# A change to a kernel

A Trainium2 kernel in raw Bass. Each change is traced through the code before it is run; then its result is given, and at the end why.

## The inputs

The reference program's inputs, by name, type and shape:

~~~text
L0_attn_x: float32 [4, 512, 128]
L0_attn_wq: float32 [1024, 128]
L0_attn_bq: float32 [1024]
L0_attn_wk: float32 [1024, 128]
L0_attn_bk: float32 [1024]
L0_attn_wv: float32 [1024, 128]
L0_attn_bv: float32 [1024]
L0_attn_wo: float32 [128, 1024]
L0_attn_bo: float32 [128]
L0_ffn_keys: float32 [16, 128]
L0_ffn_w1: float32 [16, 512, 128]
L0_ffn_b1: float32 [16, 512]
L0_ffn_w2: float32 [16, 128, 512]
L0_ffn_b2: float32 [16, 128]
L0_ffn_rw: float32 [16, 128]
L0_ffn_rb: float32 [16]
L0_c: float32 [4, 128]
L0_wmod: float32 [128, 768]
~~~

## The kernel

This version passes the check below. Parts that the changes do not touch are left out, as marked.

~~~python
import concourse.bass as bass
from concourse import mybir
from contextlib import ExitStack
B, S, E = 4, 512, 128
H, DH = 16, 64
HP = H * DH // 128
TOK = B * S
QT = S // 128
NX, F, TOPK = 16, 512, 4
FT = F // 128
UNITS = HP * B
STEPS = UNITS * QT
WS = 16.0
SCORE_SCALE = DH ** -0.5
INV = 256.0
# ... lines 16 to 18 left out
ROUND = float(3 * 2 ** 22)
PHASES = [17, 16, 46]
FROM = [0, 17, 33]
BLOCKS = sum(PHASES)
FIRST_HALF = FROM[2] + 47 - PHASES[0]
PAGES = S * B // 128
REGION = (PAGES + 1) * 128
# ... lines 26 to 32 stand in the diff
def slot_a(u, i):
    b, hp = divmod(u, HP)
    if i == 0:
# ... lines 36 to 84 left out
def adaln_block(nc, x, c_t, wmod, w_qkv, b_qk, bv_t, wo_t, bo_rows, keys_t, rw_t, rb_row, w12, b2,
                cos_sin, future, identity, tri, numbers, blank, dummies, out):
    f32, f16, bf16, u32 = mybir.dt.float32, mybir.dt.float16, mybir.dt.bfloat16, mybir.dt.uint32
    ALU = mybir.AluOpType
    ACT = mybir.ActivationFunctionType
    AX = mybir.AxisListType
    ds = bass.ds
    JOBS, JOB_AT, JOB_DONE = middle_counts()
    with ExitStack() as ctx:
        def sb(name, shape, dt=f32):
            return ctx.enter_context(nc.sbuf_tensor(name, shape, dt))
        def sem(name):
            return ctx.enter_context(nc.semaphore(name))
        b2_flat = nc.dram_tensor("b2_flat", (2, NX, E), f16).ap()
        xg = nc.dram_tensor("xg", (NX * REGION + PHASES[2] * 128, ROW // 2), u32).ap()
        xg_pages = xg.rearrange("(n p) e -> n p e", p=128)
        yk = nc.dram_tensor("yk", (ROWS + SPARE * 128, E), f32).ap()
# ... lines 102 to 112 left out
        def early(cols, dt=f32):
# ... lines 114 to 118 left out
        future_raw = early(128)
# ... lines 120 to 129 left out
        ident = sb("ident", [128, 128])
        ident_b = sb("ident_b", [128, 128], bf16)
        future_b = sb("future_b", [128, 128], bf16)
        rope = sb("rope", [128, 2, S])
        bqk = sb("bqk", [128, 2, HP])
# ... lines 135 to 149 left out
        back_row = tmp[:, 0, QT * TOPK * NX:QT * (TOPK + 1) * NX].rearrange("p (t x) -> p t x", t=QT)
# ... lines 151 to 162 left out
        ident_h = sb("ident_h", [128, 128], f16)
# ... lines 164 to 182 left out
        taken = sb("taken", [128, QT, NX], f16)
        taken_sum = sb("taken_sum", [128, NX], f16)
        prior = sb("prior", [128, B, NX], f16)
# ... lines 186 to 194 left out
        ceil_half = sb("ceil_half", [128, NX])
        done_by = sb("done_by", [128, 2, NX])
# ... lines 197 to 213 stand in the diff
        w1_all = [raw_wide[0][:, :], raw_wide[1][:, :], stage[:, :]]
        w1_now = [part[:, 0:F].bitcast(f16).rearrange("p (q f) -> p q f", q=2) for part in w1_all]
        b1_now = [part[:, F:REC1] for part in w1_all]
        w2_now = [rot_s[0], rot_s[1], p_sb[QT - 1][0], p_sb[QT - 1][1]]
        y_all = vo[1][:, :, :, :].rearrange("p g i d -> p (g i d)")
        y_sb = [y_all[:, n * E:(n + 1) * E] for n in range(YR)]
        ot_all = ot[:, :, :].rearrange("p n s -> p (n s)")
        g_f32 = [qk[:, n // 2, n % 2, :] for n in range(GR)]
# ... lines 222 to 224 left out
        bank = [ctx.enter_context(nc.psum_tensor(f"bank{n}", [128, 512], f32)) for n in range(2)]
# ... lines 226 to 229 left out
        ld_c, ld_wm, ld_k, ld_b, ld_bv = sem("ld_c"), sem("ld_wm"), sem("ld_k"), sem("ld_b"), sem("ld_bv")
        ld_wv, ld_wqk, ld_wo = sem("ld_wv"), sem("ld_wqk"), sem("ld_wo")
        ld_x = [sem(f"ld_x{b}") for b in range(B)]
        consts, cleared, bias_scaled, masks_here = (sem(n) for n in (
            "consts", "cleared", "bias_scaled", "masks_here"))
        silu_e, silu_v, mod_mm, mod_ev, wide_mm, wide_ev = (sem(n) for n in (
            "silu_e", "silu_v", "mod_mm", "mod_ev", "wide_mm", "wide_ev"))
        split_hi, split_lo, dve_own, pool_own = sem("split_hi"), sem("split_lo"), sem("dve_own"), sem("pool_own")
        ln_var, ln_rstd, ln_xn, ln_tr, ln_f32, ln_hi, ln_lo = (sem(n) for n in (
            "ln_var", "ln_rstd", "ln_xn", "ln_tr", "ln_f32", "ln_hi", "ln_lo"))
        v0_mm, v0_a, v0_v = sem("v0_mm"), sem("v0_a"), sem("v0_v")
        bv_here, gates_kept = sem("bv_here"), sem("gates_kept")
        mid_ready, mid_free = sem("mid_ready"), sem("mid_free")
        swapped = [sem(f"swapped{m}") for m in range(2)]
        sin_done, cos_done, rot_sum, qk_hi_done, qk_lo_done = (sem(n) for n in (
            "sin_done", "cos_done", "rot_sum", "qk_hi_done", "qk_lo_done"))
        score_mm, maxed, exp_done, pt_mm, pt_a, pt_b, pv_mm, o_inv, o_ev, inverted, inv_high = (sem(n) for n in (
            "score_mm", "maxed", "exp_done", "pt_mm", "pt_a", "pt_b", "pv_mm", "o_inv", "o_ev", "inverted", "inv_high"))
        fw_ld, fw_hi, fw_lo, fw2_ld = sem("fw_ld"), sem("fw_hi"), sem("fw_lo"), sem("fw2_ld")
        half_sum, gated, added = sem("half_sum"), sem("gated"), sem("added")
        tok_norm, tok_scaled, tok_ready, row_hi, row_lo = sem("tok_norm"), sem("tok_scaled"), sem("tok_ready"), sem("row_hi"), sem("row_lo")
        keys_done, shifted, top_exp, w4_ready, taken_ready, slots_ready, owner_ready, found_ready = (sem(n) for n in (
            "keys_done", "shifted", "top_exp", "w4_ready", "taken_ready", "slots_ready", "owner_ready", "found_ready"))
# ... lines 253 to 259 stand in the diff
        given = [sem(f"given{n}") for n in range(YR)]
        picked = [sem(f"picked{n}") for n in range(2 * QT)]
        fin, fin_pool, stored = [sem(f"fin{g}") for g in range(2)], sem("fin_pool"), sem("stored")
# ... lines 263 to 270 left out
        def early_parts_used(engine):
# ... lines 272 to 275 left out
            engine.wait_ge(masks_here, 3)
        block = ctx.enter_context(nc.Block())
        @block.sync
        def _(sp):
# ... lines 280 to 284 left out
            sp.dma_start(ident[:, :], identity).then_inc(ld_wm, 16)
            sp.dma_start(wm, wmod.rearrange("p (m e) -> p m e", m=6)).then_inc(ld_wm, 16)
            sp.dma_start(w_raw[:, 0:2048], w_qkv[:, 0:2048]).then_inc(ld_wqk, 16)
            sp.dma_start(rope[:, :, :], cos_sin).then_inc(ld_b, 16)
            sp.dma_start(bqk[:, :, :], b_qk).then_inc(ld_b, 16)
            sp.dma_start(w_raw[:, 2048:3072], w_qkv[:, 2048:3072]).then_inc(ld_wv, 16)
            sp.dma_start(future_raw, future).then_inc(ld_b, 16)
# ... lines 292 to 331 left out
            sp.wait_ge(o_ev, 3 * HP)
            sp.dma_start(b2_rows, b2_flat.rearrange("n x e -> (n x) e")).then_inc(b2_here, 16)
# ... lines 334 to 351 stand in the diff
            def load_rows(half, n):
                if n == 0:
                    for s in range(YR):
                        sp.wait_ge(given[s], 16 * len(range(s, (FIRST_HALF, BLOCKS)[half], YR)))
                if half and n < 2 * QT - BY_POOL:
                    sp.wait_ge(fin[0], n + 1)
                elif half:
                    sp.wait_ge(fin[0], n + 1)
                sp.dma_start(y_sel[n], yk[(half * 2 * QT + n) * 512:(half * 2 * QT + n + 1) * 512, :].rearrange("(p k) e -> p k e", k=TOPK)).then_inc(picked[n], 16)
# ... lines 361 to 384 left out
        def _(pe):
            mm = nc.tensor.matmul
            def three(dst, a_hi, a_lo, b_hi, b_lo):
                mm(dst, a_hi, b_hi, start=True, stop=False)
                mm(dst, a_hi, b_lo, start=False, stop=False)
                return mm(dst, a_lo, b_hi, start=False, stop=True)
# ... lines 391 to 396 left out
            pe.wait_ge(ld_wm, 32)
# ... lines 398 to 409 left out
            def project(u, m):
# ... lines 411 to 417 left out
                cols = slice(hp * 128, hp * 128 + 128)
                three(bank[0][:, :], w_hi[:, m, cols], w_lo[:, m, cols], h_hi(b), h_lo(b)).then_inc(mid_ready, 1)
            def v_product(b, k, dst):
                t, part = divmod(k, 2)
                toks = slice(t * 128, (t + 1) * 128)
                cols = slice(part * 512, part * 512 + 512)
                return three(dst, h_hi(b)[:, toks], h_lo(b)[:, toks], w_hi[:, 2, cols], w_lo[:, 2, cols])
            def first_values(k):
                if k == 0:
                    pe.wait_ge(split_lo, 3)
                if 2 <= k < 6:
                    pe.wait_ge(wide_ev, k - 1)
                if k == 1:
                    pe.wait_ge(ln_f32, 1)
                if k == 7:
                    pe.wait_ge(v0_a, 1)
                v_product(0, k, bank[(7, 5, 1, 2, 3, 4, 6, 7)[k]][:, :]).then_inc(v0_mm, 1)
# ... lines 435 to 440 left out
            def job_on_pe(job):
# ... lines 442 to 472 left out
                elif kind == "wo":
                    b, part = job[1:]
                    heads = range(part * 4, part * 4 + 4)
                    pe.wait_ge(o_ev, b * HP + part * 4 + 4)
# ... lines 477 to 508 left out
            def scores(u, i):
# ... lines 510 to 512 left out
                if g >= 2:
                    pe.wait_ge(exp_done, 2 * g - 2)
                elif g == 0:
                    pe.wait_ge(v0_a, 4)
                    pe.wait_ge(v0_v, 4)
                    pe.wait_ge(masks_here, 3)
# ... lines 519 to 526 left out
            def transposes(g):
                i = g % QT
                for a in range(2):
                    pe.wait_ge(exp_done, g * 2 + a + 1)
# ... lines 531 to 538 left out
            def values(u):
                b, hp = divmod(u, HP)
                pe.wait_ge(pt_a, (u + 1) * QT)
                pe.wait_ge(pt_b, copies_by_dve((u + 1) * QT))
                if u:
                    pe.wait_ge(o_ev, u)
# ... lines 545 to 547 left out
                    pe.wait_ge(mid_free, JOB_DONE[("v", b, 7)])
                for j in range(QT):
                    for a in range(2):
# ... lines 551 to 566 stand in the diff
                if J >= 2:
                    pe.wait_ge(y_ev, J - 1)
                else:
                    pe.wait_ge((pt_a, pt_b)[J], (STEPS, copies_by_dve(STEPS))[J])
                if J in FROM:
                    pe.wait_ge(mid_free, JOB_DONE[("table", FROM.index(J))])
                if J == 0:
                    pe.wait_ge(b2_here, 16)
                pe.wait_ge(gelu_done, J * FT + FT)
                dst = bank[2 + J % 2][:, 0:E]
                mm(dst, hot[:, J:J + 1].broadcast_to([2 * NX, 128]), b2_rows, start=True, stop=False)
                for f in range(FT):
                    cols = slice(f * 128, (f + 1) * 128)
                    last = mm(dst, g_f32[J % GR][:, cols], w2_now[J % W2R][:, cols], start=False, stop=f == FT - 1)
                last.then_inc(down_mm, 1)
            for g in range(STEPS + QT):
                u, i = divmod(g, QT)
                if u < UNITS:
                    scores(u, i)
                    if slot_a(u, i):
# ... lines 587 to 594 stand in the diff
                    transposes(g - LAG)
# ... lines 596 to 608 stand in the diff
            act.wait_ge(ld_c, 16)
            A(c_tmp[:, :], c_col[:, :], ACT.Exp, scale=-1.0).then_inc(silu_e, 1)
            def split_qkv(m):
                act.wait_ge((ld_wqk, ld_wqk, ld_wv)[m], 16)
                A(w_hi[:, m, :], w_raw[:, m * 1024:(m + 1) * 1024], ACT.Copy, scale=WS).then_inc(split_hi, 1)
            def ln_round(b):
# ... lines 615 to 618 left out
                A(h_hi(b), h_f32, ACT.Copy).then_inc(ln_hi, 1)
            def unscale(u, m):
# ... lines 621 to 623 left out
                elif n == 0:
                    act.wait_ge(bias_scaled, 1)
                act.wait_ge(mid_ready, JOB_AT[("qk"[m], u)])
                A(raw[m][:, :], bank[0][:, :], ACT.Identity, bias=bqk[:, m, u % HP:u % HP + 1],
                  scale=(-SCORE_SCALE / WS, 1.0 / WS)[m]).then_inc(mid_free, 1)
            def v_out(b, k, src):
                t, part = divmod(k, 2)
                return vo[b % 2][:, part * 4:part * 4 + 4, t, :], src.rearrange("p (g d) -> p g d", g=4)
# ... lines 632 to 639 stand in the diff
                A(gate[:, :, :], bank[1 + n][:, :].rearrange("p (b e) -> p b e", b=B), ACT.Copy).then_inc(wide_ev, 1)
            def first_values(k):
                act.wait_ge(v0_mm, k + 1)
                dst, src = v_out(0, k, bank[(7, 5, 1, 2, 3, 4, 6, 7)[k]][:, :])
                A(dst, src, ACT.Copy, scale=1.0 / WS).then_inc(v0_a, 1)
            act.wait_ge(consts, 1)
            act.wait_ge(wide_mm, 4)
            A(scale_b[:, :, :], bank[3][:, :].rearrange("p (b e) -> p b e", b=B), ACT.Identity, bias=ones[:, 0:1]).then_inc(wide_ev, 1)
            A(shift_b[:, :, :], bank[4][:, :].rearrange("p (b e) -> p b e", b=B), ACT.Copy).then_inc(wide_ev, 1)
            first_values(0)
            first_values(2)
            unscale(1, 0)
            first_values(4)
            unscale(1, 1)
            first_values(6)
            def exps(u, i):
# ... lines 656 to 659 left out
                for a in range(2):
                    k = 2 * i + a
                    A(p_sb[i][a][:, 0:n], pair[i % 2][:, a, 0:n], ACT.Exp, bias=row_max[u % 2][:, k:k + 1], scale=-1.0,
                      accum_out=row_sum[u % 2][:, k:k + 1]).then_inc(exp_done, 1)
            def evacuate(g):
                i = g % QT
                act.wait_ge(pt_mm, g * 2 + (2 if i == 0 else 1))
                if i == 0:
                    A(pt_all[:, :, 0, :], turned[:, :, 0:128], ACT.Copy).then_inc(pt_a, 1)
                    return
                A(pt_sb[0][:, i:4 * i + 1:3, :], bank[2][:, 0:(i + 1) * 128].rearrange("p (j k) -> p j k", k=128), ACT.Copy).then_inc(pt_a, 1)
            def job_on_act(job):
# ... lines 672 to 674 left out
                elif kind == "n":
                    act.wait_ge(mid_ready, JOB_AT[job])
                    A(ot[:, job[1] % 4, :], bank[0][:, :], ACT.Copy).then_inc(mid_free, 1)
                elif kind == "v" and job[2] < 5:
                    act.wait_ge(mid_ready, JOB_AT[job])
                    dst, src = v_out(job[1], job[2], bank[0][:, :])
                    A(dst, src, ACT.Copy, scale=1.0 / WS).then_inc(mid_free, 1)
                elif kind == "ln2":
                    act.wait_ge(mid_ready, JOB_AT[job])
                    act.wait_ge(ln_lo, min(B, job[1] + 3))
                    A(h_f32, bank[0][:, :], ACT.Copy).then_inc(mid_free, 1)
                    A(mid[:, :], bank[0][:, :], ACT.Square).then_inc(mid_free, 1)
            def row_round(b):
                act.wait_ge(tok_ready, b + 1)
                A(rows_of(b)[:, :, 0:E], tok_f32, ACT.Copy).then_inc(row_hi, 1)
            def top_exps(b):
                act.wait_ge(shifted, b + 1)
                A(w4[:, b, :, :], w4[:, b, :, :], ACT.Exp).then_inc(top_exp, 1)
            def expert_high(e):
# ... lines 694 to 696 left out
                A(fw[:, e, 0:F], stage[:, 0:F], ACT.Copy, scale=WS).then_inc(fw_hi, 1)
            def gelu(J):
                if J == 0:
                    act.wait_ge(score_mm, STEPS)
                if J >= GR:
                    act.wait_ge(down_mm, J - GR + 1)
# ... lines 703 to 718 stand in the diff
                job = slot_a(u, i) if u < UNITS else ("n", UNITS - 2) if i == 1 else None
                if job:
                    job_on_act(job)
                if i % 2 and u < UNITS:
                    exps(u, i)
                if 0 <= g - LAG < STEPS:
# ... lines 725 to 730 stand in the diff
                    expert_high(u // 2)
                if b + 1 < B and hp == 1 and i == 1:
                    ln_round(b + 1)
                if b == 0 and hp == 6 and i == 0:
                    act.wait_ge(ld_k, 16 * 6)
                    A(b2_hl[:, 0, :], b2_raw[:, :], ACT.Copy, scale=WS).then_inc(b2_hi_done, 1)
# ... lines 737 to 742 left out
            for J in range(BLOCKS + FLAG):
                if J in TAIL:
# ... lines 745 to 750 stand in the diff
                    row_round(B - 1)
                if J == 14:
                    top_exps(B - 1)
        @block.vector
        def _(dve):
# ... lines 756 to 780 left out
            def normalise(ln, b):
                dve.wait_ge(ln_rstd, LN_AT[(ln, b)])
                for t in range(QT):
                    last = v.tensor_scalar(tok_f32[:, t, :], x_tok[:, b * QT + t, :], mv[:, t, 0:1], rstd[:, t:t + 1],
                                           ALU.subtract, ALU.mult)
                last.then_inc((ln_xn, tok_norm)[ln - 1], 1)
            def modulate(b, src):
                v.tensor_scalar(h_f32, src, mod_t[:, 1, b:b + 1], mod_t[:, 0, b:b + 1], ALU.mult, ALU.add).then_inc(ln_f32, 1)
            def qkv_low(m):
                dve.wait_ge(split_hi, m + 1)
                v.scalar_tensor_tensor(w_lo[:, m, :], w_raw[:, m * 1024:(m + 1) * 1024], WS, w_hi[:, m, :],
# ... lines 792 to 797 stand in the diff
            dve.wait_ge(mod_ev, 1)
            step(v.tensor_scalar_add(mod_t[:, 1, :], mod_t[:, 1, :], 1.0))
            dve.wait_ge(ln_tr, 1)
            modulate(0, bank[5][:, :])
# ... lines 802 to 808 stand in the diff
            def v_out(b, k, src):
                t, part = divmod(k, 2)
                return vo[b % 2][:, part * 4:part * 4 + 4, t, :], src.rearrange("p (g d) -> p g d", g=4)
            def first_values(k):
# ... lines 813 to 829 stand in the diff
            first_values(7)
            v.memset(minus[:, :], -1.0).then_inc(consts, 1)
            v.memset(ones_h[:, :], 1.0).then_inc(consts, 1)
            def take_max(u, i):
                dve.wait_ge(score_mm, u * QT + i + 1)
                v.tensor_reduce(row_max[u % 2][:, 2 * i:2 * i + 2], pair[i % 2][:, :, 0:(i + 1) * 128],
                                axis=AX.X, op=ALU.min).then_inc(maxed, 1)
# ... lines 837 to 842 left out
            def invert(u):
                dve.wait_ge(exp_done, u * 8 + 8)
# ... lines 845 to 847 left out
            def keep_size(n, part):
# ... lines 849 to 855 left out
                else:
                    v.scalar_tensor_tensor(gate, sign, -1.0, gate, ALU.add, ALU.mult).then_inc(gates_kept, 1)
            def job_on_dve(job):
                kind = job[0]
                if kind == "n":
                    dve.wait_ge(mid_free, JOB_DONE[job])
                    dve.wait_ge(pv_mm, job[1] + 1)
                    v.tensor_tensor(ot[:, job[1] % 4, :], bank[1][:, :], ot[:, job[1] % 4, :], ALU.mult).then_inc(o_ev, 1)
                elif kind == "v":
                    t, part = divmod(job[2], 2)
                    dve.wait_ge(mid_ready, JOB_AT[job])
                    v.tensor_scalar(vo[job[1] % 2][:, part * 4:part * 4 + 4, t, :], bank[0][:, :].rearrange("p (g d) -> p g d", g=4),
                                    1.0 / WS, None, ALU.mult).then_inc(mid_free, 1)
                elif kind == "ln1":
                    dve.wait_ge(mid_ready, JOB_AT[job])
                    v.tensor_scalar(h_f32, bank[0][:, :], mod_t[:, 1, job[1]:job[1] + 1], mod_t[:, 0, job[1]:job[1] + 1],
                                    ALU.mult, ALU.add).then_inc(mid_free, 1)
# ... lines 873 to 894 left out
            def choose(b, part):
# ... lines 896 to 911 left out
                else:
                    with nc.allow_low_precision(reason="sums of at most 16 ones are exact"):
                        v.tensor_reduce(taken[:, :, :], onehot[:, :, :, :].rearrange("p t k x -> p t x k"),
                                        axis=AX.X, op=ALU.add).then_inc(taken_own, 1)
                        dve.wait_ge(taken_own, b + 1)
                        sums = v.tensor_reduce((taken_sum[:, :] if b else prior[:, 0, :]), taken[:, :, :].rearrange("p t x -> p x t"),
                                               axis=AX.X, op=ALU.add)
# ... lines 919 to 922 left out
            def weights_of(b, part):
# ... lines 924 to 926 left out
                pairs = rows_of(b)[:, :, 2 * E:ROW]
                if part == 0:
# ... lines 929 to 931 left out
                    step(v.tensor_tensor(w4[:, b, :, :], w4[:, b, :, :], w4_sum[:, :].unsqueeze(2).broadcast_to([128, QT, TOPK]),
                                         ALU.mult))
                elif part == 1:
                    dve.wait_ge(row_lo, b + 1)
                    step(v.tensor_tensor(spread[:, :, :, :], hot_now, w4[:, b, :, :].unsqueeze(3).broadcast_to(each), ALU.mult))
                    step(v.tensor_reduce(pairs.bitcast(f32).rearrange("p t (x two) -> p t x two", two=2)[:, :, :, 1],
                                         spread[:, :, :, :].rearrange("p t k x -> p t x k"), axis=AX.X, op=ALU.add))
# ... lines 939 to 945 stand in the diff
                if b:
                    step(v.tensor_copy(count[:, b, :], bank[0][:, QT * NX:(QT + 1) * NX]))
# ... lines 948 to 952 left out
            def slots_of(b, part):
                each = [128, QT, TOPK, NX]
                if part == 0:
                    step(v.tensor_tensor(onehot[:, :, :, :], onehot[:, :, :, :],
                                         rank[:, :, :].unsqueeze(2).broadcast_to(each), ALU.mult))
# ... lines 958 to 964 left out
            def plan(phase, part):
# ... lines 966 to 995 left out
                elif part == 2:
                    step(v.tensor_scalar(grid[:, 0:wide], upto[:, 0:wide], place, None, ALU.is_le))
                    step(v.tensor_tensor(first[:, 0:wide], base[:, 1:wide + 1], base[:, 0:wide], ALU.subtract))
                    step(v.tensor_tensor(first[:, 0:wide], first[:, 0:wide], grid[:, 0:wide], ALU.mult))
# ... lines 1000 to 1002 left out
                    step(v.tensor_tensor(grid[:, 0:wide], grid[:, 0:wide], ups, ALU.mult))
                    v.reduce_sum(found[:, 0:1], grid[:, 0:wide], AX.X).then_inc(found_ready, 1)
            def take_table(phase):
                n, j = PHASES[phase], FROM[phase]
                at_16 = num[0:2 * NX, 5 * NX + QT * TOPK + 1:5 * NX + QT * TOPK + 2]
# ... lines 1008 to 1014 stand in the diff
                    dve.wait_ge(ld_bv, 32)
                    v.tensor_copy(bv_wide, bv_col[:, :].unsqueeze(2).broadcast_to([128, HP, 128])).then_inc(bv_here, 1)
                if hp == 1 and i == 0:
                    dve.wait_ge(ld_k, 16 * 6)
                    v.scalar_tensor_tensor(k_w[:, :], k_t[:, :], 2.0, rw_sb[:, :], ALU.mult, ALU.add).then_inc(keys_done, 1)
                    v.scalar_tensor_tensor(k_neg[:, :], k_t[:, :], -1.0, k_t[:, :], ALU.mult, ALU.mult).then_inc(keys_done, 1)
# ... lines 1021 to 1026 left out
                if hp == 7 and i == 0:
                    dve.wait_ge(b2_hi_done, 1)
                    v.scalar_tensor_tensor(b2_hl[:, 1, :], b2_raw[:, :], WS, b2_hl[:, 0, :], ALU.mult, ALU.subtract).then_inc(b2_split, 1)
            def follow(b, hp, i):
# ... lines 1031 to 1045 left out
                elif at == (6, 2):
                    weights_of(b, 1)
                elif at == (6, 3):
                    weights_of(b, 2)
                elif at in ((7, 0), (7, 1)):
# ... lines 1051 to 1053 left out
            def place_expert(J):
                if J == 0:
                    dve.wait_ge(fw_lo, NX)
                    dve.wait_ge(fw2_ld, 16 * NX)
                    dve.wait_ge(rot_sum, 2 * UNITS)
# ... lines 1059 to 1065 stand in the diff
                v.tensor_copy(w1_all[J % W1R], records[:, ds(e, 1), 0:REC1].squeeze(1))
# ... lines 1067 to 1072 stand in the diff
                if u < UNITS:
                    take_max(u, i)
                job = slot_a(u, i) if u < UNITS else ("n", UNITS - 2) if i == 1 else None
# ... lines 1076 to 1079 left out
                if 0 <= g - LAG < STEPS:
                    evacuate(g - LAG)
                if b and u < UNITS and (hp, i) == (2, 3):
                    dve.wait_ge(added, b)
# ... lines 1084 to 1089 stand in the diff
                    e = u // 2
                    dve.wait_ge(fw_hi, e + 1)
                    v.scalar_tensor_tensor(fw[:, e, F:2 * F], stage[:, 0:F], WS, fw[:, e, 0:F], ALU.mult, ALU.subtract).then_inc(fw_lo, 1)
# ... lines 1093 to 1109 left out
            def add_up(half, n):
# ... lines 1111 to 1114 left out
                step(v.tensor_reduce(total, y_sel[n].rearrange("p k e -> p e k"), axis=AX.X, op=ALU.add))
                step(v.tensor_tensor(total, total, gate_b[:, t // QT, :], ALU.mult))
                v.tensor_tensor(x_tok[:, t, :], x_tok[:, t, :], total, ALU.add).then_inc(fin[half], 1)
# ... lines 1118 to 1123 stand in the diff
                if J == 5:
                    job_on_dve(TAIL[4])
# ... lines 1126 to 1161 left out
        def _(pool):
# ... lines 1163 to 1172 left out
            def rotated(u, m):
                n = 2 * u + m
                pool.wait_ge(swapped[m], 32 * (u + 1))
                g.tensor_tensor(raw[m][:, :], raw[m][:, :], rope[:, 0, :], ALU.mult).then_inc(cos_done, 1)
# ... lines 1177 to 1181 left out
            def inverse_parts(u):
# ... lines 1183 to 1185 left out
                g.tensor_scalar(inv_parts[:, 0, :], row_inv[:, :], INV, None, ALU.mult).then_inc(inv_high, 1)
                pool.wait_ge(inv_high, 2 * u + 1)
                g.tensor_scalar(row_inv[:, :], row_inv[:, :], INV, None, ALU.mult).then_inc(inv_high, 1)
# ... lines 1189 to 1194 left out
            def add_attention(b):
# ... lines 1196 to 1199 left out
                g.tensor_tensor(part, part, gate_a[:, b, :].unsqueeze(1).broadcast_to(every), ALU.mult).then_inc(gated, 1)
                pool.wait_ge(gated, b + 1)
                g.tensor_tensor(tiles, tiles, part, ALU.add).then_inc(added, 1)
            def scale_tokens(b):
                pool.wait_ge(wide_ev, 4)
                pool.wait_ge(tok_norm, b + 1)
                g.tensor_tensor(tok_f32, tok_f32, scale_b[:, b, :].unsqueeze(1).broadcast_to(every), ALU.mult).then_inc(tok_scaled, 1)
# ... lines 1207 to 1211 left out
            def send(b, tile, k):
# ... lines 1213 to 1216 left out
                g.indirect_dma_start(out=xg, out_offset=bass.IndirectOffsetOnAxis(ap=slot[:, b, tile, k:k + 1], axis=0),
                                     in_=hb_words[:, b, tile * (ROW // 2):(tile + 1) * (ROW // 2)], in_offset=None).then_inc(scattered[b], 16)
            def sends(b, some):
# ... lines 1220 to 1228 stand in the diff
                total, two = tmp[:, 0, 0:E], tmp[:, 1, 0:2 * E].rearrange("p (k e) -> p k e", k=2)
                pool.wait_ge(picked[n], 32)
                step(g.tensor_tensor(two, y_sel[n][:, 0:2, :], y_sel[n][:, 2:4, :], ALU.add))
                step(g.tensor_tensor(total, two[:, 0, :], two[:, 1, :], ALU.add))
                step(g.tensor_tensor(total, total, gate_b[:, t // QT, :], ALU.mult))
                g.tensor_tensor(x_tok[:, t, :], x_tok[:, t, :], total, ALU.add).then_inc(fin_pool, 1)
            rsqrt(1, 0)
            pool.wait_ge(ld_b, 48)
# ... lines 1237 to 1239 left out
            for u in range(UNITS):
                b, hp = divmod(u, HP)
# ... lines 1242 to 1278 left out
def kernel(**inputs):
# ... lines 1280 to 1286 left out
    laid = {
# ... lines 1288 to 1294 left out
        "bo_rows": np.broadcast_to(arr("L0_attn_bo"), (128, E)),
        "keys_t": arr("L0_ffn_keys").T,
        "rw_t": arr("L0_ffn_rw").T,
        "rb_row": arr("L0_ffn_rb").reshape(1, NX),
        "w12": np.concatenate([
            arr("L0_ffn_w1").transpose(0, 2, 1),
            arr("L0_ffn_b1").reshape(NX, FT, 128).transpose(0, 2, 1),
            arr("L0_ffn_w2").transpose(0, 2, 1).reshape(NX, FT, 128, E).transpose(0, 2, 1, 3).reshape(NX, 128, FT * E)], axis=2),
        "b2": arr("L0_ffn_b2"),
        "tri": np.triu(np.ones((128, 128), np.float16), 1),
        "numbers": np.concatenate([
            np.broadcast_to(np.concatenate([np.arange(NX), np.arange(NX) * REGION, np.arange(NX) * (PAGES + 1)]), (128, 3 * NX)),
            np.arange(S * TOPK).reshape(QT, 128, TOPK).transpose(1, 0, 2).reshape(128, -1),
# ... lines 1308 to 1316 stand in the diff
    angle = np.concatenate([freqs, freqs], axis=1).astype(np.float64).T
    sign = np.where(np.arange(DH) % 2 == 0, -1.0, 1.0)[:, None]
    table = np.stack([np.cos(angle), np.sin(angle) * sign], axis=1)
    laid["cos_sin"] = np.concatenate([table, table], axis=0).astype(np.float32)
    query, key = np.arange(128)[:, None], np.arange(128)[None, :]
    laid["future"] = np.where(key > query, -NEG, 0.0).astype(np.float32)
    laid["identity"] = np.eye(128, dtype=np.float32)
    nc = bacc.Bacc("TRN2", target_bir_lowering=False, num_devices=1)
    arrays, aps = {}, {}
    for name, a in laid.items():
        a = np.ascontiguousarray(a)
# ... lines 1328 to 1333 left out
~~~

## The check

Each version is built for the chip and then run in the instruction-level simulator with its race detector on. The run must end, and the outputs must be finite and agree with the reference within bounds. A version can fail by a data race, a semaphore race, a deadlock, NaN or inf, wrong values, a read of memory that it has not written, or a refusal by the build. The simulator fills memory that was never written with NaN and refuses most reads of bytes that still belong to an earlier tile.

## Change 1, to the kernel above

~~~diff
--- before.py
+++ after.py
@@ -26,7 +26,7 @@
 SPARE = NX + PHASES[2]
 ROWS = B * S * TOPK
 PT_BLOCKS = 3 * (QT - 1) + QT
-XT, YR, GR, W1R, W2R = 16, 32, 4, 3, 4
+RX, XT, YR, GR, W1R, W2R = 12, 4, 32, 4, 3, 4
 ROW = 2 * E + 4 * NX
 REC1, REC = F + FT, 2 * F + FT
 FLAG = 2
@@ -197,17 +197,18 @@
         found = sb("found", [128, 2])
         slot_f = sb("slot_f", [128, QT, TOPK])
         slot = sb("slot", [128, B, QT, TOPK], u32)
-        owner = sb("owner", [1, 3, BLOCKS], u32)
+        owner = sb("owner", [1, 2, BLOCKS], u32)
         fill_at = sb("fill_at", [1, NX], u32)
         hot = sb("hot", [2 * NX, BLOCKS], f16)
-        back = sb("back", [128, BLOCKS, 2], u32)
-        gate_of = back[:, :, :].bitcast(f32)
+        pair_of = sb("pair_of", [128, BLOCKS + 1, 2])
+        row_of = sb("row_of", [128, BLOCKS + 1], u32)
         end = [0]
         def late(cols, dt=f32):
             words = cols if dt == f32 else cols // 2
             part = vo[0][:, :, :, :].rearrange("p g i d -> p (g i d)")[:, end[0]:end[0] + words]
             end[0] += words
             return part if dt == f32 else part.bitcast(dt)
+        rows_in = [late(ROW, f16) for _ in range(RX)]
         xt = [late(2 * E, f16).rearrange("p (h t) -> p h t", h=2) for _ in range(XT)]
         b2_rows = late(E, f16)[0:2 * NX, :]
         assert end[0] <= HP * QT * 128
@@ -253,7 +254,8 @@
         fill_ready, filled, taken_own = sem("fill_ready"), sem("filled"), sem("taken_own")
         b2_hi_done, b2_split, b2_out, b2_here = sem("b2_hi_done"), sem("b2_split"), sem("b2_out"), sem("b2_here")
         scattered = [sem(f"scattered{b}") for b in range(B)]
-        ld_xt = [sem(f"ld_xt{n}") for n in range(XT)]
+        ld_rows = [sem(f"ld_rows{n}") for n in range(RX)]
+        tr_mm, xt_a, xt_v, pair_here, row_here = sem("tr_mm"), sem("xt_a"), sem("xt_v"), sem("pair_here"), sem("row_here")
         up_mm, gelu_done, down_mm, y_ev = (sem(n) for n in (
             "up_mm", "gelu_done", "down_mm", "y_ev"))
         expert_here, y_pool = sem("expert_here"), sem("y_pool")
@@ -334,18 +336,17 @@
             def load_tile(J):
                 for phase in range(3):
                     if J == FROM[phase]:
-                        sp.wait_ge(owner_ready, 3 * phase + 3)
+                        sp.wait_ge(owner_ready, 2 * phase + 2)
                         for b in ((0, 1), (2,), (3,))[phase]:
                             sp.wait_ge(scattered[b], 16 * QT * TOPK)
                 if J == FROM[2]:
                     sp.wait_ge(filled, 16 * NX)
                     sp.wait_ge(cleared, 16 * 8)
-                if J >= XT:
-                    sp.wait_ge(up_mm, J - XT + 1)
+                if J >= RX:
+                    sp.wait_ge(tr_mm, J - RX + 1)
+                    sp.wait_ge(pair_here, J - RX + 1)
                 page = sp.value_load(owner[0:1, 1, J:J + 1], min_val=0, max_val=NX * (PAGES + 1) + PHASES[2] - 1)
-                sp.dma_start_transpose(out=xt[J % XT], in_=xg_pages[ds(page, 1), :, 0:E].squeeze(0).bitcast(f16)).then_inc(ld_xt[J % XT], 16)
-                pair_at = sp.value_load(owner[0:1, 2, J:J + 1], min_val=E // 2, max_val=E // 2 + NX - 1)
-                sp.dma_start(back[:, J, :], xg_pages[ds(page, 1), :, :].squeeze(0).rearrange("p (c two) -> p c two", two=2)[:, ds(pair_at, 1), :].squeeze(1)).then_inc(ld_xt[J % XT], 16)
+                sp.dma_start(rows_in[J % RX].bitcast(u32), xg_pages[ds(page, 1), :, :].squeeze(0)).then_inc(ld_rows[J % RX], 16)
             def fill(e):
                 row = sp.value_load(fill_at[0:1, e:e + 1], min_val=0, max_val=NX * REGION - 128)
                 sp.dma_start(xg[ds(row, 128), :], blank).then_inc(filled, 16)
@@ -551,16 +552,24 @@
                         last = mm(bank[1][a * 64:a * 64 + 64, j * 128:S], vo[b % 2][:, hp, j, a * 64:a * 64 + 64],
                                   pt_sb[a][:, 4 * j:3 * j + QT, :], start=j == 0, stop=j == QT - 1, skip_group_check=True)
                 last.then_inc(pv_mm, 1)
+            def turn(J):
+                pe.wait_ge(ld_rows[J % RX], 16 * (J // RX + 1))
+                if J >= 2:
+                    pe.wait_ge((xt_a, xt_v)[J % 2], J // 2)
+                else:
+                    pe.wait_ge(exp_done, 2 * STEPS)
+                for h in range(2):
+                    last = mm(bank[6 + J % 2][:, h * E:(h + 1) * E], rows_in[J % RX][:, h * E:(h + 1) * E], ident_h[:, :],
+                              start=True, stop=True, skip_group_check=True)
+                last.then_inc(tr_mm, 1)
             def up(J):
-                if J == 0:
-                    pe.wait_ge(exp_done, 2 * STEPS)
                 pe.wait_ge(expert_here, J + 1)
-                pe.wait_ge(ld_xt[J % XT], 32 * (J // XT + 1))
-                if J >= 3:
-                    pe.wait_ge(gelu_done, (J - 2) * FT)
+                pe.wait_ge((xt_a, xt_v)[J % 2], J // 2 + 1)
+                if J >= 2:
+                    pe.wait_ge(gelu_done, (J - 1) * FT)
                 for f in range(FT):
                     cols = slice(f * 128, (f + 1) * 128)
-                    last = three(bank[4 + J % 3][:, cols], w1_now[J % W1R][:, 0, cols], w1_now[J % W1R][:, 1, cols],
+                    last = three(bank[4 + J % 2][:, cols], w1_now[J % W1R][:, 0, cols], w1_now[J % W1R][:, 1, cols],
                                  xt[J % XT][:, 0, :], xt[J % XT][:, 1, :])
                 last.then_inc(up_mm, 1)
             def down(J):
@@ -587,8 +596,9 @@
                         job_on_pe(slot_a(u, i))
                 elif i == 1:
                     job_on_pe(("n", UNITS - 2))
-                elif i == 3:
-                    up(1)
+                if g == STEPS + 3:
+                    up(0)
+                    turn(2)
                 if i == 3 and u:
                     values(u - 1)
                 if 0 <= g - LAG < STEPS:
@@ -596,13 +606,17 @@
                 if u < UNITS and slot_b(u, i):
                     job_on_pe(slot_b(u, i))
                 if g == STEPS + 2:
-                    up(0)
-            for J in range(2, BLOCKS + FLAG):
+                    turn(0)
+                    turn(1)
+            for J in range(1, BLOCKS + FLAG):
                 if J in TAIL:
                     job_on_pe(TAIL[J])
                 if J < BLOCKS:
                     up(J)
-                down(J - FLAG)
+                if J + 2 < BLOCKS:
+                    turn(J + 2)
+                if J >= FLAG:
+                    down(J - FLAG)
         @block.scalar
         def _(act):
             A = nc.scalar.activation
@@ -632,8 +646,8 @@
             ln_round(0)
             split_qkv(0)
             split_qkv(1)
+            split_qkv(2)
             unscale(0, 0)
-            split_qkv(2)
             unscale(0, 1)
             act.wait_ge(wide_mm, 2)
             for n, gate in enumerate((gate_a, gate_b)):
@@ -703,16 +717,23 @@
                 act.wait_ge(up_mm, J + 1)
                 for f in range(FT):
                     cols = slice(f * 128, (f + 1) * 128)
-                    A(g_f32[J % GR][:, cols], bank[4 + J % 3][:, cols], ACT.Gelu, bias=b1_now[J % W1R][:, f:f + 1],
+                    A(g_f32[J % GR][:, cols], bank[4 + J % 2][:, cols], ACT.Gelu, bias=b1_now[J % W1R][:, f:f + 1],
                       scale=1.0 / WS).then_inc(gelu_done, 1)
+            def take_turned(J):
+                act.wait_ge(tr_mm, J + 1)
+                if J >= XT:
+                    act.wait_ge(up_mm, J - XT + 1)
+                elif J == 0:
+                    act.wait_ge(o_ev, 3 * HP)
+                A(xt[J % XT], bank[6][:, 0:2 * E].rearrange("p (h t) -> p h t", h=2), ACT.Copy, scale=INV).then_inc(xt_a, 1)
             def output_rows(J):
                 act.wait_ge(down_mm, J + 1)
-                act.wait_ge(ld_xt[J % XT], 32 * (J // XT + 1))
+                act.wait_ge(pair_here, J + 1)
                 if J >= YR:
                     act.wait_ge(given[J % YR], 16 * (J // YR))
                 elif J == 0:
                     act.wait_ge(pv_mm, UNITS)
-                A(y_sb[J % YR], bank[2 + J % 2][:, 0:E], ACT.Copy, scale=gate_of[:, J, 1:2]).then_inc(y_ev, 1)
+                A(y_sb[J % YR], bank[2 + J % 2][:, 0:E], ACT.Copy, scale=pair_of[:, J, 1:2]).then_inc(y_ev, 1)
             for g in range(STEPS + QT):
                 u, i = divmod(g, QT)
                 b, hp = divmod(u, HP)
@@ -725,6 +746,8 @@
                     evacuate(g - LAG)
                 if i % 2 == 0 and u < UNITS:
                     exps(u, i)
+                if g == STEPS + 2:
+                    take_turned(0)
                 if u >= UNITS:
                     continue
                 if i == 3 and u % 2 == 0:
@@ -745,6 +768,8 @@
                     job_on_act(TAIL[J])
                 if J < BLOCKS:
                     gelu(J)
+                if J + 2 < BLOCKS and J % 2 == 0:
+                    take_turned(J + 2)
                 if J >= FLAG:
                     output_rows(J - FLAG)
                 if J == 11:
@@ -792,6 +817,9 @@
                                        ALU.mult, ALU.subtract).then_inc(split_lo, 1)
             dve.wait_ge(ld_x[0], 16)
             statistics(0)
+            dve.wait_ge(ld_wm, 32)
+            v.tensor_copy(ident_b[:, :], ident[:, :]).then_inc(masks_here, 1)
+            v.tensor_scalar(ident_h[:, :], ident[:, :], 1.0 / INV, None, ALU.mult).then_inc(masks_here, 1)
             normalise(1, 0)
             dve.wait_ge(mod_mm, 1)
             v.tensor_copy(mod_t[:, :, :], bank[0][:, 0:2 * B].rearrange("p (m b) -> p m b", m=2)).then_inc(mod_ev, 1)
@@ -802,7 +830,10 @@
             qkv_low(0)
             dve.wait_ge(ln_hi, 1)
             v.tensor_tensor(h_lo(0), h_f32, h_hi(0), ALU.subtract).then_inc(ln_lo, 1)
+            dve.wait_ge(ld_b, 48)
+            v.tensor_scalar(bqk[:, 0, :], bqk[:, 0, :], -SCORE_SCALE, None, ALU.mult).then_inc(bias_scaled, 1)
             qkv_low(1)
+            qkv_low(2)
             def sine(u, m):
                 dve.wait_ge(swapped[m], 32 * (u + 1))
                 v.tensor_tensor(rot_s[m][:, :], rot_s[m][:, :], rope[:, 1, :], ALU.mult).then_inc(sin_done, 1)
@@ -813,17 +844,11 @@
                 dve.wait_ge(v0_mm, k + 1)
                 dst, src = v_out(0, k, bank[(7, 5, 1, 2, 3, 4, 6, 7)[k]][:, :])
                 v.tensor_scalar(dst, src, 1.0 / WS, None, ALU.mult).then_inc(v0_v, 1)
-            dve.wait_ge(ld_wm, 32)
-            dve.wait_ge(ld_b, 48)
-            v.tensor_scalar(bqk[:, 0, :], bqk[:, 0, :], -SCORE_SCALE, None, ALU.mult).then_inc(bias_scaled, 1)
+            v.tensor_copy(future_b[:, :], future_raw).then_inc(masks_here, 1)
             sine(0, 0)
-            qkv_low(2)
+            first_values(1)
             sine(0, 1)
-            first_values(1)
             first_values(3)
-            v.tensor_copy(ident_b[:, :], ident[:, :]).then_inc(masks_here, 1)
-            v.tensor_copy(future_b[:, :], future_raw).then_inc(masks_here, 1)
-            v.tensor_scalar(ident_h[:, :], ident[:, :], 1.0 / INV, None, ALU.mult).then_inc(masks_here, 1)
             sine(1, 0)
             first_values(5)
             sine(1, 1)
@@ -939,7 +964,7 @@
                 else:
                     step(v.tensor_tensor(spread[:, :, :, :], hot_now, own_row.unsqueeze(3).broadcast_to(each), ALU.mult))
                     step(v.tensor_reduce(back_row[:, :, :], spread[:, :, :, :].rearrange("p t k x -> p t x k"), axis=AX.X, op=ALU.add))
-                    v.tensor_scalar_add(pairs.bitcast(u32).rearrange("p t (x two) -> p t x two", two=2)[:, :, :, 0], back_row[:, :, :],
+                    v.tensor_scalar_add(pairs.bitcast(f32).rearrange("p t (x two) -> p t x two", two=2)[:, :, :, 0], back_row[:, :, :],
                                         float(b * S * TOPK)).then_inc(w4_ready, 1)
             def ranks(b):
                 dve.wait_ge(mid_ready, JOB_AT[("count", b)])
@@ -1008,7 +1033,6 @@
                 dve.wait_ge(mid_ready, JOB_AT[("table", phase)])
                 v.tensor_copy(owner[0:1, 0, j:j + n], bank[0][0:1, 0:n]).then_inc(owner_ready, 1)
                 v.tensor_copy(owner[0:1, 1, j:j + n], bank[0][0:1, 64:64 + n]).then_inc(owner_ready, 1)
-                v.tensor_scalar_add(owner[0:1, 2, j:j + n], bank[0][0:1, 0:n], float(E // 2)).then_inc(owner_ready, 1)
                 v.tensor_scalar(hot[:, j:j + n], bank[0][0:2 * NX, 0:n], at_16, 1.0 / WS, ALU.is_equal, ALU.mult).then_inc(mid_free, 1)
             def prepare(hp, i):
                 if hp == 0 and i == 3:
@@ -1059,7 +1083,7 @@
                 if J == 2:
                     dve.wait_ge(pt_mm, 2 * STEPS)
                 if J in FROM:
-                    dve.wait_ge(owner_ready, 3 * FROM.index(J) + 3)
+                    dve.wait_ge(owner_ready, 2 * FROM.index(J) + 2)
                 e = dve.value_load(owner[0:1, 0, J:J + 1], min_val=0, max_val=NX - 1)
                 if J >= W1R:
                     dve.wait_ge(gelu_done, (J - W1R + 1) * FT)
@@ -1067,6 +1091,18 @@
                 if J >= W2R:
                     dve.wait_ge(down_mm, J - W2R + 1)
                 v.tensor_copy(w2_now[J % W2R][:, :], records[:, ds(e, 1), REC1:REC].squeeze(1)).then_inc(expert_here, 1)
+                dve.wait_ge(ld_rows[J % RX], 16 * (J // RX + 1))
+                v.tensor_copy(pair_of[:, J, :], rows_in[J % RX][:, 2 * E:ROW].bitcast(f32).rearrange("p (x two) -> p x two", two=2)[:, ds(e, 1), :].squeeze(1)).then_inc(pair_here, 1)
+                if J % 2 or J == BLOCKS - 1:
+                    dve.wait_ge(pair_here, J + 1)
+                    v.tensor_copy(row_of[:, J // 2 * 2:J + 1], pair_of[:, J // 2 * 2:J + 1, 0]).then_inc(row_here, 1)
+            def take_turned(J):
+                dve.wait_ge(tr_mm, J + 1)
+                if J >= XT:
+                    dve.wait_ge(up_mm, J - XT + 1)
+                elif J == 1:
+                    dve.wait_ge(o_ev, 3 * HP)
+                v.tensor_scalar(xt[J % XT], bank[7][:, 0:2 * E].rearrange("p (h t) -> p h t", h=2), INV, None, ALU.mult).then_inc(xt_v, 1)
             for g in range(STEPS + QT):
                 u, i = divmod(g, QT)
                 b, hp = divmod(u, HP)
@@ -1084,6 +1120,8 @@
                     statistics(b - 1)
                 if g in (STEPS, STEPS + 1):
                     place_expert(g - STEPS)
+                if g == STEPS + 2:
+                    take_turned(1)
                 if u >= UNITS:
                     continue
                 if i == 2 and u % 2 == 1:
@@ -1118,6 +1156,8 @@
             for J in range(2, BLOCKS + 1):
                 if J < BLOCKS:
                     place_expert(J)
+                if J < BLOCKS and J % 2:
+                    take_turned(J)
                 last = B - 1
                 if J == 3:
                     job_on_dve(TAIL[2])
@@ -1220,9 +1260,9 @@
                 for n in some:
                     send(b, n // TOPK, n % TOPK)
             def give(J):
-                pool.wait_ge(ld_xt[J % XT], 32 * (J // XT + 1))
+                pool.wait_ge(row_here, J // 2 + 1)
                 pool.wait_ge(y_ev, J + 1)
-                g.indirect_dma_start(out=yk, out_offset=bass.IndirectOffsetOnAxis(ap=back[:, J, 0:1], axis=0),
+                g.indirect_dma_start(out=yk, out_offset=bass.IndirectOffsetOnAxis(ap=row_of[:, J:J + 1], axis=0),
                                      in_=y_sb[J % YR], in_offset=None).then_inc(given[J % YR], 16)
             def add_up(n):
                 t = 2 * QT + n
@@ -1308,9 +1348,9 @@
             np.broadcast_to(np.concatenate([np.ones(NX - 1), [1 - NX], np.ones(NX - 1), [0]]), (128, 2 * NX)),
             np.arange(128)[:, None], np.arange(128)[:, None] % NX], axis=1).astype(np.float32),
         "blank": np.concatenate([np.zeros((128, E)), np.stack([ROWS + np.arange(NX)[None, :] * 128 + np.arange(128)[:, None],
-                                                              np.zeros((128, NX))], axis=2).reshape(128, 2 * NX)], axis=1).astype(np.uint32),
+                                                              np.zeros((128, NX))], axis=2).reshape(128, 2 * NX)], axis=1).astype(np.float32).view(np.uint32),
         "dummies": np.concatenate([np.zeros((PHASES[2] * 128, E + 2 * NX - 2)), ROWS + NX * 128 + np.arange(PHASES[2] * 128)[:, None],
-                                   np.zeros((PHASES[2] * 128, 1))], axis=1).astype(np.uint32),
+                                   np.zeros((PHASES[2] * 128, 1))], axis=1).astype(np.float32).view(np.uint32),
     }
     theta = np.float64(10000.0) ** (np.arange(0, DH, 2) / DH)
     freqs = np.arange(S, dtype=np.float32)[:, None] * (np.float32(1.0) / theta.astype(np.float32))[None, :]
~~~

### Trace

1. The diff in order:
- Constants: RX=12 row slots, XT 16→4.
- Buffers: `owner` loses row 2. `back` gives way to `pair_of` (f32) and `row_of` (u32). `rows_in` is carved from `vo[0]`.
- Semaphores: `ld_xt` is replaced by `ld_rows` (12), `tr_mm`, `xt_a`, `xt_v`, `pair_here` and `row_here`.
- SP: one plain page load replaces the transpose and the pair load.
- PE: `turn` into banks 6 and 7. `up` rotates over banks 4 and 5. The calls are moved.
- ACT: `split_qkv(2)` is earlier, `gelu` uses two banks, `take_turned` handles even blocks, and `output_rows` takes its scale from `pair_of`.
- DVE: masks, bias scaling and `qkv_low(2)` are earlier. Row numbers become f32. `place_expert` copies pairs and rows. `take_turned` handles odd blocks.
- Pool: `give` waits `row_here`.
- Host: `blank` and `dummies` hold f32 bit patterns.

2. Does the late area still fit? The limit is HP\*QT\*128 = 8\*4\*128 = 4096 words. ROW = 256+64 = 320 f16 = 160 words, so the twelve slots take 1920. `xt` takes 4\*128 = 512 and `b2_rows` 64, for a total of 2496. It fits. Outside it, `pair_of` 640 B + `row_of` 320 B replaces 632 B of `back` and 316 B of `owner`, about 12 B of growth. Semaphores: 16 go and 12+5 come, one more. No limit is threatened by the printed change.

3. Is the row layout preserved? The old pair sat at pair number E//2+e, that is words 128+2e and 129+2e. The new source `rows_in[...][:, 2 * E:ROW].bitcast(f32)` starts at word 128 and takes pair e, the same words. The DMA moves 160 words on both sides. `blank` has 128+32 words and `dummies` 128+30+1+1. Both are converted by value to f32 and then viewed as u32. `weights_of` part 2 now writes f32. All three writers of the row number therefore agree. The largest is below 8192+62\*128 = 16128, exact in f32, and `v.tensor_copy(row_of...)` converts it to u32 for the offset.

4. Can the identity matmul spread a NaN across a page? `mm(..., rows_in, ident_h)` multiplies every row by zeros, so one bad row would spoil its page. Every page row was already read for its scatter index. Real rows carry finite hi and lo parts, and fill and dummy rows have zero features. Phase 2 still waits `filled` and `cleared`. The product computes rows.T/256, and `INV`=256 restores it. Both factors are powers of two, so normal values survive the f16 write. Operands are f16 in SBUF and the output is fp32 in PSUM, 256 columns of one bank.

5. Two `start=True` matmuls share bank 6 or 7. The Trainium skill's PSUM page says that the first flag clears bits, not data. Neither half accumulates, so the second start harms nothing.

6. Row slots. J=0..11 load freely. J=12 waits `tr_mm` 1 and `pair_here` 1, the only readers of slot 0. `ld_rows[0]` then goes to 32, and readers ask 16\*(12//12+1)=32. J=78 uses slot 6, waits 67 and 67, and readers ask 16\*7=112. The next increment never starts before both readers of the old one have passed. A single DMA per slot keeps the count unambiguous. The first use of `vo[0]` follows SP's `wait_ge(o_ev, 3 * HP)` for the b2 load; the exact calls of `load_tile` are left out.

7. Banks 6 and 7. `turn(0)` and `turn(1)` wait `exp_done` 2\*STEPS, covering the score banks. `turn(2)` waits `xt_a`≥1 and `turn(3)` `xt_v`≥1. `turn(40)` waits `xt_a`≥20, after blocks 0..38 even. Evacuation reads after `tr_mm` J+1. ACT touches only 6 and DVE only 7, so two readers never meet in a bank.

8. Banks 4 and 5. `up(0)` follows `turn(0)` on PE, hence after all exps. `up(2)` waits `gelu_done` 4, `up(3)` 8, and `up(78)` 77\*4: block J-2 is read out each time. `gelu` uses 4+J%2 too.

9. `xt` slots. `take_turned(4)` waits `up_mm` 1 and `take_turned(78)` waits 75, so the previous user J-4 is finished. `up(J)` waits J//2+1 on the matching semaphore: 0→1, 1→1, 2→2, 77→39, 78→40. The first writers wait `o_ev` 24 before overwriting `vo[0]`; later ones follow on the same engine.

10. Could the three engines cycle at the start?
- PE at STEPS+2 issues turns 0 and 1 after its transposes; ACT and DVE take them in the same step, after their evacuations.
- PE at STEPS+3 issues `up(0)` and `turn(2)`, which need `expert_here` 1 (DVE at STEPS) and `xt_a` 1.
- PE J=1: `up(1)`, then `turn(3)`. ACT J=0: `gelu(0)`, then `take_turned(2)`.
- PE J=2: `up(2)` needs `xt_a` 2, already obtainable.
- DVE J=3: `place_expert(3)` needs `gelu_done` 4, and `take_turned(3)` needs `tr_mm` 4 from PE J=1.

No cycle.

11. The middle and end. At J=40 ACT's `take_turned(42)` needs `turn(42)`, issued after `up(40)`, which `gelu(40)` already awaited. DVE `place_expert(41)` needs `down_mm` 38, from PE iteration 39. ACT's last call is J=76 taking 78, and DVE's last odd block is 77. Totals are `xt_a` 40 and `xt_v` 39. Closed.

12. Row numbers. `row_of` is written at odd J after waiting `pair_here` J+1, so the same-engine read-after-write is guarded. Odd blocks through 77 give 39 increments and J=78 gives the fortieth. `give(78)` asks 40 and `give(0)` asks 1. The new dependence is that `give(J)` for even J below 78 needs `place_expert(J+1)` and its load.

13. Does that dependence close a loop at a phase edge or at FIRST_HALF=63? `give(16)`, `give(32)` and `give(62)` now need loads 17, 33 and 63. Load 33 needs `scattered[3]`, and `load_rows(0,0)` on SP waits `given` through block 62. A loop closes if Pool gives 32 before its last sends, or if SP reads rows before load 63. Those call orders are left out. This stays a residual risk, as does any SP order that needs more than 12 loads ahead.

14. Owner counts. `take_table` now increments `owner_ready` twice per phase; SP and DVE wait 2, 4 and 6. `mid_free` is still one increment.

15. Prologue. ACT issues split 2 before `unscale(0, 0)`, waiting only on `ld_wv`. DVE `qkv_low(2)` waits `split_hi` 3, now available without `bias_scaled`. Bias scaling precedes `qkv_low(1)` and waits `ld_b` 48, whose three loads are printed with no wait between them. `first_values(1)` needs PE product 1, which follows `split_lo` 3, and DVE has given that. `masks_here` still totals 3, and the printed waits ask for 3. `ident` is loaded under `ld_wm` 32, awaited before its copies.

16. Every printed count, bank and slot closes. The riskiest new access is the reload of a row slot under the PE turn and the DVE pair copy, closed by `sp.wait_ge(tr_mm, J - RX + 1)` together with the `pair_here` wait. What remains is a deadlock through unseen SP or Pool order. The forecast is a pass.

Verdict before the run: it passes the check (chance of passing: 79 in 100).

### Result

The version passed the check.

## Why change 1 passed

A near version failed with a data race:

~~~text
PsumBankConflict: PSUM bank conflict (core 0): Activation READ(pair1) and the earlier PE WRITE(pair1) both use PSUM bank 7, partitions 0-31, and nothing orders them: the earlier instruction is PE instruction #2399 and engine Activation is only synchronized with PE instructions through #2397.
Prior Instruction I-5324 :  PE Matmult out=[dt.float32@pair1_set+896:[[1024, 128], [1, 128]]] in=[dt.float16@ident_h_set:[[128, 128], [1, 128]], dt.float16@vo0_set+448:[[8192, 128], [1, 128]]] start_tensor_calc=True stop_tensor_calc=True tile_size=(128, 128) tile_position=(0, 0)  update:S[tr_mm]++1
[cut]
~~~

From that version to this one:

~~~diff
--- before.py
+++ after.py
@@ -560,5 +560,5 @@
                     pe.wait_ge(exp_done, 2 * STEPS)
                 for h in range(2):
-                    last = mm(bank[7][:, (J % 2 * 2 + h) * E:(J % 2 * 2 + h + 1) * E], rows_in[J % RX][:, h * E:(h + 1) * E], ident_h[:, :],
+                    last = mm(bank[6 + J % 2][:, h * E:(h + 1) * E], rows_in[J % RX][:, h * E:(h + 1) * E], ident_h[:, :],
                               start=True, stop=True, skip_group_check=True)
                 last.then_inc(tr_mm, 1)
@@ -566,9 +566,9 @@
                 pe.wait_ge(expert_here, J + 1)
                 pe.wait_ge((xt_a, xt_v)[J % 2], J // 2 + 1)
-                if J >= 3:
-                    pe.wait_ge(gelu_done, (J - 2) * FT)
+                if J >= 2:
+                    pe.wait_ge(gelu_done, (J - 1) * FT)
                 for f in range(FT):
                     cols = slice(f * 128, (f + 1) * 128)
-                    last = three(bank[4 + J % 3][:, cols], w1_now[J % W1R][:, 0, cols], w1_now[J % W1R][:, 1, cols],
+                    last = three(bank[4 + J % 2][:, cols], w1_now[J % W1R][:, 0, cols], w1_now[J % W1R][:, 1, cols],
                                  xt[J % XT][:, 0, :], xt[J % XT][:, 1, :])
                 last.then_inc(up_mm, 1)
@@ -718,5 +718,5 @@
                 for f in range(FT):
                     cols = slice(f * 128, (f + 1) * 128)
-                    A(g_f32[J % GR][:, cols], bank[4 + J % 3][:, cols], ACT.Gelu, bias=b1_now[J % W1R][:, f:f + 1],
+                    A(g_f32[J % GR][:, cols], bank[4 + J % 2][:, cols], ACT.Gelu, bias=b1_now[J % W1R][:, f:f + 1],
                       scale=1.0 / WS).then_inc(gelu_done, 1)
             def take_turned(J):
@@ -726,5 +726,5 @@
                 elif J == 0:
                     act.wait_ge(o_ev, 3 * HP)
-                A(xt[J % XT], bank[7][:, 0:2 * E].rearrange("p (h t) -> p h t", h=2), ACT.Copy, scale=INV).then_inc(xt_a, 1)
+                A(xt[J % XT], bank[6][:, 0:2 * E].rearrange("p (h t) -> p h t", h=2), ACT.Copy, scale=INV).then_inc(xt_a, 1)
             def output_rows(J):
                 act.wait_ge(down_mm, J + 1)
@@ -1103,5 +1103,5 @@
                 elif J == 1:
                     dve.wait_ge(o_ev, 3 * HP)
-                v.tensor_scalar(xt[J % XT], bank[7][:, 2 * E:4 * E].rearrange("p (h t) -> p h t", h=2), INV, None, ALU.mult).then_inc(xt_v, 1)
+                v.tensor_scalar(xt[J % XT], bank[7][:, 0:2 * E].rearrange("p (h t) -> p h t", h=2), INV, None, ALU.mult).then_inc(xt_v, 1)
             for g in range(STEPS + QT):
                 u, i = divmod(g, QT)
~~~

The tightest place is the pair of turns that PE issues back to back, `turn(0)` and `turn(1)`. Neither waits for an evacuation, because that wait begins at `J >= 2`. In `take_turned(0)` ACT waits `tr_mm` ≥ 1 and `o_ev` ≥ 24, and neither orders its read against `turn(1)`.

This version keeps them apart by bank. `bank[6 + J % 2]` sends block 0 to bank 6, which ACT reads, and block 1 to bank 7, which DVE reads. `turn(2)` reuses bank 6 only after `xt_a` ≥ 1, and `turn(3)` reuses bank 7 only after `xt_v` ≥ 1.

The near version put all turns in bank 7, in disjoint columns. The message's output offset 896 is 512+384, bank 7 column 384. Its input offset 448 is 320+128, row slot 1, second half. So the write is the second matmul of `turn(1)`, PE #2399, and ACT was synchronised only through #2397, which by count ends `turn(0)`.

The deciding rule is in the message and in the Trainium skill's PSUM page: a collision is per bank and quadrant, whatever the columns. Freeing bank 6 meant moving `up` and `gelu` to `4 + J % 2`, and the wait `(J - 1) * FT` protects that shorter rotation.

The trace in hindsight. Step 7 decided it: even turns in bank 6 for ACT, odd turns in bank 7 for DVE, each reuse behind its own semaphore. Step 8 closed the rotation that freed bank 6: `up(2)` needs 4, `up(3)` 8, `up(78)` 308. 

Step 16 called the row-slot reload the riskiest access; the near version's run shows the sharper one was the bank split of step 7. Step 13 rested on left-out call orders of SP and Pool; the pass settles its deadlock doubt for the simulator. Step 6 left the calls of `load_tile` unseen, and step 10 does not see the value of `LAG`; this run met no fault there either. A run on the chip is not run.

To carry over. When PE results are double-buffered for two evacuating engines, check that buffers written with no evacuation wait between them lie in different PSUM banks, since disjoint columns of one bank and quadrant still collide. When a bank is taken from another rotation to do this, recount that rotation's reuse wait.
